# A change to a kernel

A Trainium2 kernel in raw Bass. Each change is traced through the code before it is run; then its result is given, and at the end why.

## The inputs

From the reference program:

~~~python
kernel_name = 'mk_metaformer_d1_conv_nhwc128_9d13c5'
~~~

The reference program's inputs, by name, type and shape:

~~~text
x: float32 [4, 256, 128, 128]
L0_conv_wq: float32 [256, 256]
L0_conv_wk: float32 [256, 256]
L0_conv_wv: float32 [256, 256]
L0_conv_wo: float32 [256, 256]
L0_conv_rq: float32 [16, 16, 128, 128]
L0_conv_rk: float32 [16, 16, 128, 128]
L0_conv_rv: float32 [16, 16, 128, 128]
L0_conv_Gq: float32 [16, 1, 1, 1]
L0_conv_Gk: float32 [16, 1, 1, 1]
L0_conv_Gv1: float32 [16, 1, 1, 1]
L0_conv_Gv2: float32 [16, 1, 1, 1]
L0_ffn_gate_w: float32 [64, 128]
L0_ffn_gate_b: float32 [64]
L0_ffn_weight1: float32 [64, 129, 512]
L0_ffn_weight2: float32 [64, 513, 128]
~~~

## The kernel

This version passes the check below. Parts that the changes do not touch are left out, as marked.

~~~python
from contextlib import ExitStack
import concourse.bass as bass
from concourse import mybir
P = 128
ALU = mybir.AluOpType
ACT = mybir.ActivationFunctionType
BF16 = mybir.dt.bfloat16
F32 = mybir.dt.float32
U32 = mybir.dt.uint32
AX_X = mybir.AxisListType.X
N, C, H, W = 4, 256, 128, 128
NH = 16
HD = C // NH
PIX = H * W
CHALF = C // P
EXPERTS, TOPK, HID = 64, 8, 512
CONV_EPS, TOKEN_EPS = 1e-6, 1e-5
ROOT = float(C) ** -0.25
BANK = 512
class Scope:
    def __init__(self, nc, ctx, phase):
        self.nc, self.ctx, self.phase = nc, ctx, phase
    def sb(self, name, shape, dt=F32):
        return self.ctx.enter_context(self.nc.sbuf_tensor(f"{self.phase}_{name}", shape, dt))
    def ps(self, name, shape, dt=F32):
        return self.ctx.enter_context(self.nc.psum_tensor(f"{self.phase}_{name}", shape, dt))
    def sem(self, name):
        return self.ctx.enter_context(self.nc.semaphore(f"{self.phase}_{name}"))
# ... lines 29 to 49 left out
        rv_loaded = [s.sem(f"rv_loaded{u}") for u in range(2)]
# ... lines 51 to 77 left out
        def _(act):
            with act.Fori(0, NH // 2) as i:
                for u in range(2):
                    act.wait_ge(rv_copied, 4 * (2 * i + u) + 8)
                    act.dma_start(d["rv_t"][bass.ds(2 * i + u, 1)].rearrange("h w x -> (h w) x"),
                                  rv_out[u][:, :, :].rearrange("w j c -> w (j c)")).then_inc(rv_stored[u], 16)
            for u in range(2):
                act.wait_ge(rv_stored[u], 16 * (NH // 2 + 1))
# ... lines 86 to 112 left out
        def _(pool):
            make_identity(pool, ident, ident_zero, ident_ready)
# ... lines 115 to 134 left out
ROWS = 8
CHUNK = ROWS * W
NCHUNK = N * PIX // CHUNK
GROUPS = CHALF * ROWS
class LayerNorm:
    TICKS = 8
# ... lines 141 to 187 left out
def project(nc, d):
    with ExitStack() as ctx:
        s = Scope(nc, ctx, "proj")
        TILES = 8
# ... lines 192 to 204 left out
        v_done, v_read = s.sem("v_done"), s.sem("v_read")
        stored = [s.sem(f"stored{u}") for u in range(2)]
        v_stored = [s.sem(f"v_stored{u}") for u in range(2)]
# ... lines 208 to 228 left out
                def normalise(m, v):
                    dve.wait_ge(x_loaded[v], 16 * m + 32 - 16 * v)
                    ln.mean_of(dve, x[v][:, :, :], m)
                    ln.centre(dve, x[v][:, :, :], m).then_inc(centred, 1)
                    ln.variance(dve, m)
                    dve.wait_ge(v_done, 4 * m + 4)
                    ln.scale(dve, xn[v][:, :, :].rearrange("c a (i w) -> c (a i) w", w=W), m).then_inc(xn_ready, 1)
# ... lines 236 to 254 left out
                def store(m, v):
                    act.wait_ge(qk_read, TILES * m + TILES + 4)
                    act.dma_start(d["qk"][:, bass.ds(m * CHUNK, CHUNK)].rearrange("(t o) x -> o t x", t=4), qk_out[v][:, :, :]).then_inc(stored[v], 16)
                    act.wait_ge(v_read, 4 * m + 8)
                    act.dma_start(d["v_t"][:, :, bass.ds(m * ROWS, ROWS), :].rearrange("h w i c -> w h (i c)"),
                                  v_out[v][:, :, :, :].rearrange("w h i c -> w h (i c)")).then_inc(v_stored[v], 16)
# ... lines 261 to 307 left out
IU = 64
HU = H // IU
UPH = N * HU
UNITS = NH * UPH
G = 4
JG = W // G
JB = BANK // IU
ROUNDS = JG // JB
PR = 8
PIECES = IU // PR
FILLS = IU // 16
QROWS = 32
QUARTERS = IU // QROWS
JT = 4 * JB
TILES_R = JG // JT
STORES_R = W // JT
def attend(nc, d):
    with ExitStack() as ctx:
        s = Scope(nc, ctx, "att")
        rs = s.sb("rs", [P, JG, W])
        gain = s.sb("gain", [P, 1])
        qk = s.sb("qk", [P, IU, JG])
        own_q = [s.sb(f"own_q{b}", [P, QROWS // G, W]) for b in range(2)]
        own_k = [s.sb(f"own_k{b}", [P, QROWS // G, W]) for b in range(2)]
        rv = s.sb("rv", [P, W, HD])
        vt = s.sb("vt", [P, IU, HD])
        scores = [s.sb(f"scores{v}", [P, IU, W]) for v in range(2)]
        att_v = [s.sb(f"att_v{b}", [P, 4, W]) for b in range(2)]
        att_r = s.sb("att_r", [P, IU, JT])
        negmax, total, inverse = ([s.sb(f"{n}{v}", [P, IU]) for v in range(2)] for n in ("negmax", "total", "inverse"))
        ps = s.ps("ps", [P, 8, BANK])
        rs_loaded, gain_loaded, rs_ready, qk_loaded, rv_loaded, v_loaded = (s.sem(n) for n in ("rs_loaded", "gain_loaded", "rs_ready", "qk_loaded", "rv_loaded", "v_loaded"))
        own_loaded = [s.sem(f"own_loaded{b}") for b in range(2)]
        rel_done, own_done, rel_read, added = (s.sem(n) for n in ("rel_done", "own_done", "rel_read", "added"))
        maxed, exped, summed, inverted, normed = (s.sem(n) for n in ("maxed", "exped", "summed", "inverted", "normed"))
        v_done, r_done, v_read, r_read = (s.sem(n) for n in ("v_done", "r_done", "v_read", "r_read"))
        v_stored = [s.sem(f"v_stored{b}") for b in range(2)]
        r_stored = s.sem("r_stored")
        block = ctx.enter_context(nc.Block())
        def steps(eng, step):
            step(0, 0, True, False, False)
            step(1, 1, True, True, False)
            with eng.Fori(1, UNITS // 2) as i:
                for v in range(2):
                    step(2 * i + v, v, True, True)
            step(UNITS, 0, False, True)
        def later(eng, semaphore, value):
            if not (isinstance(value, int) and value <= 0):
                eng.wait_ge(semaphore, value)
        @block.sync
        def _(sp):
            tables = (d["rq"], d["rk"])
            att_v_out = d["att_v"].rearrange("n c (i w) -> n c i w", w=W)
            def load_relative(h, u):
                later(sp, rel_done, ROUNDS * u)
                for g in range(G):
                    for t in range(2):
                        at = slice(32 * g + HD * t, 32 * g + HD * t + HD)
                        sp.dma_start(rs[at, :, :].rearrange("c j w -> c (j w)"),
                                     tables[t][:, bass.ds(h, 1), g * JG:(g + 1) * JG, :].rearrange("c h j w -> (c h) (j w)")).then_inc(rs_loaded, 16)
                        sp.dma_start(gain[at, :], d["gain_t"][t, bass.ds(h, 1)].to_broadcast([HD, 1])).then_inc(gain_loaded, 16)
            def load_qk(h, k, u):
                later(sp, rel_done, ROUNDS * u)
                pixel = (k // HU) * PIX + (k % HU) * IU * W
                for g in range(G):
                    sp.dma_start(qk[32 * g:32 * g + 32, :, :],
                                 d["qk"][bass.ds(h * 32, 32), pixel:pixel + IU * W].rearrange("r (i w) -> r i w", w=W)[:, :, g * JG:(g + 1) * JG]).then_inc(qk_loaded, 16)
            def load_own(h, k, u, q):
                later(sp, own_done, PIECES * u + (q - 1) * (PIECES // QUARTERS))
                pixel = (k // HU) * PIX + (k % HU) * IU * W + q * QROWS * W
                for t, tile in ((0, own_q), (1, own_k)):
                    for g in range(G):
                        rows = d["qk"][bass.ds(h * 32 + t * HD, HD), pixel:pixel + QROWS * W].rearrange("r (a x) -> r a x", a=QROWS // 16)
                        sp.dma_start(tile[q % 2][32 * g:32 * g + HD, :, :].rearrange("r (a i) w -> r a (i w)", i=4),
                                     rows[:, :, 4 * g * W:(4 * g + 4) * W]).then_inc(own_loaded[q % 2], 16)
            def load_v(h, k, u):
                later(sp, v_done, FILLS * u)
                row = (k // HU) * H + (k % HU) * IU
                sp.dma_start(vt[:, :, :].rearrange("w i c -> w (i c)"),
                             d["v_t"][bass.ds(h, 1), :, row:row + IU, :].rearrange("h w i c -> (h w) (i c)")).then_inc(v_loaded, 16)
            def load_rv(h, u):
                later(sp, r_done, FILLS * u)
                sp.dma_start(rv[:, :, :].rearrange("w j c -> w (j c)"), d["rv_t"][bass.ds(h, 1)].rearrange("h w x -> (h w) x")).then_inc(rv_loaded, 16)
            def store_v(h, k, u, b):
                sp.wait_ge(v_read, FILLS * u + b + 1)
                n, row = k // HU, (k % HU) * IU + 16 * b
                for g in range(G):
                    sp.dma_start(att_v_out[n, bass.ds(h * HD, HD), row:row + 16, :].rearrange("c (r g) w -> c r g w", g=G)[:, :, g, :],
                                 att_v[b % 2][32 * g:32 * g + HD, :, :]).then_inc(v_stored[b % 2], 16)
            def store_r(h, k, u, b):
                sp.wait_ge(r_read, FILLS * u + 4 * b + 4)
                n, row = k // HU, (k % HU) * IU
                for g in range(G):
                    sp.dma_start(d["att_r"][n, bass.ds(h * HD, HD), g * TILES_R + b, row:row + IU, :], att_r[32 * g:32 * g + HD, :, :]).then_inc(r_stored, 16)
            def unit(h, k, u, first, last):
                nh, nk = (h, k + 1) if k + 1 < UPH else (h + 1, 0)
                ph, pk = (h, k - 1) if k else (h - 1, UPH - 1)
                if not last:
                    if k == UPH - 1:
                        load_relative(nh, u + 1)
                    load_qk(nh, nk, u + 1)
                for q in range(QUARTERS):
                    if q + 2 < QUARTERS:
                        load_own(h, k, u, q + 2)
                    elif not last:
                        load_own(nh, nk, u + 1, q + 2 - QUARTERS)
                    if not first:
                        for b in range(q * PIECES // QUARTERS, min(FILLS, (q + 1) * PIECES // QUARTERS)):
                            store_v(ph, pk, u - 1, b)
                load_v(h, k, u - 1)
                if not first:
                    for b in range(TILES_R):
                        store_r(ph, pk, u - 1, b)
                if k == 0:
                    load_rv(h, u - 1)
            load_relative(0, 0)
            load_qk(0, 0, 0)
            for q in range(2):
                load_own(0, 0, 0, q)
            for k in range(UPH):
                unit(0, k, k, k == 0, False)
            with sp.Fori(1, NH - 1) as h:
                for k in range(UPH):
                    unit(h, k, UPH * h + k, False, False)
            for k in range(UPH):
                unit(NH - 1, k, UPH * (NH - 1) + k, False, k == UPH - 1)
            for b in range(FILLS):
                store_v(NH - 1, UPH - 1, UNITS - 1, b)
            for b in range(TILES_R):
                store_r(NH - 1, UPH - 1, UNITS - 1, b)
            for b in range(2):
                sp.wait_ge(v_stored[b], 64 * (FILLS // 2) * UNITS)
            sp.wait_ge(r_stored, 64 * TILES_R * UNITS)
        @block.tensor
        def _(pe):
            def relative(u, t):
                if t == 0:
                    pe.wait_ge(rs_ready, u // UPH + 1)
                    pe.wait_ge(qk_loaded, 64 * u + 64)
                    later(pe, added, PIECES * u)
                elif t == 1:
                    later(pe, r_read, FILLS * (u - 1))
                    later(pe, v_read, FILLS * (u - 1))
                else:
                    pe.wait_ge(rel_read, ROUNDS * u + t - 1)
                for jj in range(JB):
                    for g in range(G):
                        last = pe.matmul(ps[:, 4 * (t % 2) + g, jj * IU:(jj + 1) * IU], rs[32 * g:32 * g + 32, t * JB + jj, :],
                                         qk[32 * g:32 * g + 32, :, t * JB + jj], start=True, stop=True, tile_position=(32 * g, 0))
                last.then_inc(rel_done, 1)
            def own_scores(u, p):
                q = p // (PIECES // QUARTERS)
                if p % (PIECES // QUARTERS) == 0:
                    pe.wait_ge(own_loaded[q % 2], 128 * ((QUARTERS // 2) * u + q // 2 + 1))
                if p < 2:
                    pe.wait_ge(rel_read, ROUNDS * u + ROUNDS - 1)
                else:
                    pe.wait_ge(added, PIECES * u + p - 1)
                for r in range(4):
                    for gg in range(2):
                        g = 2 * (p % 2) + gg
                        at = ((p % (PIECES // QUARTERS)) // 2) * 4 + r
                        last = pe.matmul(ps[:, g, r * W:(r + 1) * W], own_k[q % 2][32 * g:32 * g + HD, at, :], own_q[q % 2][32 * g:32 * g + HD, at, :],
                                         start=True, stop=True, tile_position=(32 * g, 0))
                last.then_inc(own_done, 1)
            def sums_with_v(u, v, b):
                if b == 0:
                    pe.wait_ge(v_loaded, 16 * u + 16)
                if b < 4 and isinstance(u, int) and u == UNITS - 1:
                    pe.wait_ge(r_read, FILLS * u)
                elif b < 4:
                    pe.wait_ge(rel_read, ROUNDS * (u + 2))
                else:
                    pe.wait_ge(v_read, FILLS * u + b - 3)
                pe.wait_ge(normed, PIECES * u + 2 * b + 2)
                for r in range(4):
                    for g in range(G):
                        i = 16 * b + 4 * r + g
                        last = pe.matmul(ps[32 * g:32 * g + HD, 4 + b % 4, r * W:(r + 1) * W], vt[:, i, :], scores[v][:, i, :],
                                         start=True, stop=True, tile_position=(0, 32 * g))
                last.then_inc(v_done, 1)
            def sums_with_r(u, v, b):
                if b == 0:
                    pe.wait_ge(rv_loaded, (u // UPH) * 16 + 16)
                    pe.wait_ge(normed, PIECES * u + PIECES)
                if b < 4:
                    pe.wait_ge(v_read, FILLS * u + FILLS - 3 + b)
                else:
                    pe.wait_ge(r_read, FILLS * u + b - 3)
                for jj in range(JB):
                    for g in range(G):
                        last = pe.matmul(ps[32 * g:32 * g + HD, 4 + b % 4, jj * IU:(jj + 1) * IU], rv[:, g * JG + b * JB + jj, :], scores[v][:, :, g * JG + b * JB + jj],
                                         start=True, stop=True, tile_position=(0, 32 * g))
                last.then_inc(r_done, 1)
            def step(u, v, now, before, second=True):
                if now:
                    for t in range(ROUNDS):
                        relative(u, t)
                for p in range(PIECES):
                    if now:
                        own_scores(u, p)
                    if before and 1 <= p <= FILLS:
                        sums_with_v(u - 1, 1 - v, p - 1)
                    if before and p >= FILLS:
                        sums_with_r(u - 1, 1 - v, p - FILLS)
            steps(pe, step)
        @block.scalar
        def _(act):
            def read_relative(u, v, t):
                act.wait_ge(rel_done, ROUNDS * u + t + 1)
                if t == 0:
                    later(act, r_done, FILLS * (u - 1))
                for gg in range(2):
                    last = act.activation(scores[v][:, :, :].rearrange("w i (g j) -> w i g j", g=G)[:, :, 2 * gg:2 * gg + 2, t * JB:(t + 1) * JB],
                                          ps[:, 4 * (t % 2) + 2 * gg:4 * (t % 2) + 2 * gg + 2, :].rearrange("w g (j i) -> w i g j", i=IU), ACT.Copy)
                last.then_inc(rel_read, 1)
            def exp_piece(u, v, p):
                act.wait_ge(maxed, PIECES * u + p + 1)
                for r in range(PR):
                    i = p * PR + r
                    last = act.activation(scores[v][:, i, :], scores[v][:, i, :], ACT.Exp, bias=negmax[v][:, i:i + 1])
                last.then_inc(exped, 1)
            def read_r(u, b):
                act.wait_ge(r_done, FILLS * u + b + 1)
                if b % 4 == 0:
                    later(act, r_stored, 64 * (TILES_R * u + b // 4))
                act.activation(att_r[:, :, (b % 4) * JB:(b % 4 + 1) * JB], ps[:, 4 + b % 4, :].rearrange("p (j i) -> p i j", i=IU), ACT.Copy).then_inc(r_read, 1)
            LATE = 1
            def step(u, v, now, before, second=True):
                for t in range(ROUNDS):
                    if now:
                        read_relative(u, v, t)
                    if before and t == 1:
                        for p in range(PIECES - LATE, PIECES):
                            exp_piece(u - 1, 1 - v, p)
                for p in range(PIECES - LATE):
                    if now:
                        exp_piece(u, v, p)
                    if before and p >= PIECES - FILLS + 1:
                        read_r(u - 1, p - (PIECES - FILLS + 1))
                if before:
                    for b in range(FILLS - LATE - 1, FILLS):
                        read_r(u - 1, b)
            steps(act, step)
        @block.vector
        def _(dve):
            def sums(u, v, p):
                rows = slice(p * PR, (p + 1) * PR)
                dve.wait_ge(exped, PIECES * u + p + 1)
                dve.tensor_reduce(total[v][:, rows], scores[v][:, rows, :], AX_X, ALU.add).then_inc(summed, 1)
                dve.wait_ge(summed, PIECES * u + p + 1)
                dve.reciprocal(inverse[v][:, rows], total[v][:, rows]).then_inc(inverted, 1)
            def read_v(u, b):
                dve.wait_ge(v_done, FILLS * u + b + 1)
                later(dve, v_stored[b % 2], 64 * ((FILLS // 2) * u + b // 2))
                dve.tensor_copy(att_v[b % 2][:, :, :].rearrange("p r w -> p (r w)"), ps[:, 4 + b % 4, :]).then_inc(v_read, 1)
            def add(u, v, p):
                rows = slice(p * PR, (p + 1) * PR)
                dve.wait_ge(own_done, PIECES * u + p + 1)
                if p == 0:
                    dve.wait_ge(rel_read, ROUNDS * u + ROUNDS)
                dve.tensor_tensor(scores[v][:, rows, :], ps[:, 2 * (p % 2):2 * (p % 2) + 2, :].rearrange("w b (i j) -> w (b i) j", j=W), scores[v][:, rows, :], ALU.add).then_inc(added, 1)
            def largest(u, v, p):
                rows = slice(p * PR, (p + 1) * PR)
                dve.wait_ge(added, PIECES * u + p + 1)
                dve.tensor_reduce(negmax[v][:, rows], scores[v][:, rows, :], AX_X, ALU.max, negate=True).then_inc(maxed, 1)
            EARLY = PIECES // 8
            def step(u, v, now, before, second=True):
                for p in range(PIECES):
                    if now:
                        add(u, v, p)
                        if p:
                            largest(u, v, p - 1)
                    if before and 2 <= p < FILLS + 2:
                        read_v(u - 1, p - 2)
                    if now and p >= PIECES - EARLY:
                        sums(u, v, p - (PIECES - EARLY))
                if now:
                    largest(u, v, PIECES - 1)
                    for p in range(EARLY, PIECES):
                        sums(u, v, p)
            steps(dve, step)
        @block.gpsimd
        def _(pool):
            def scale_relative(h):
                pool.wait_ge(rs_loaded, 128 * h + 128)
                pool.wait_ge(gain_loaded, 128 * h + 128)
                pool.tensor_tensor(rs[:, :, :], rs[:, :, :], gain[:, :].unsqueeze(2).broadcast_to([P, JG, W]), ALU.mult).then_inc(rs_ready, 1)
            def normalise(u, v, p):
                rows = slice(p * PR, (p + 1) * PR)
                pool.wait_ge(inverted, PIECES * u + p + 1)
                pool.tensor_tensor(scores[v][:, rows, :], scores[v][:, rows, :], inverse[v][:, rows].unsqueeze(2).broadcast_to([P, PR, W]),
                                   ALU.mult).then_inc(normed, 1)
            def head(h, last):
                for k in range(UPH):
                    for p in range(PIECES):
                        if k == UPH - 1 and p == PIECES // 2 and not last:
                            scale_relative(h + 1)
                        normalise(UPH * h + k, k % 2, p)
            scale_relative(0)
# ... lines 608 to 610 left out
def combine(nc, d):
    with ExitStack() as ctx:
        s = Scope(nc, ctx, "comb")
        PER = H // ROWS
# ... lines 615 to 643 left out
        DMAS = 2 + 2 + 2
        def images(eng, body, after=None):
# ... lines 646 to 678 left out
        def _(pool):
            make_identity(pool, ident, ident_zero, ident_ready)
            pool.sem_inc(att_ready, 4)
            with pool.Fori(0, N * PER // 2) as i:
                for u in range(2):
                    k = 2 * i + u
                    pool.wait_ge(loaded[u], i * 16 * DMAS + 16 * DMAS)
                    pool.wait_ge(y_done, 4 * k + 4)
                    for a in range(CHALF):
                        pool.tensor_tensor(att[u][:, a, :].rearrange("c (i g j) -> c i g j", i=ROWS, g=STORES_R),
                                           sum_v[u][:, a, :].rearrange("c (i g j) -> c i g j", i=ROWS, g=STORES_R),
                                           sum_r[u][:, a].rearrange("c g i j -> c i g j"), ALU.add).then_inc(att_ready, 1)
# ... lines 691 to 807 left out
SLOTS = N * TOPK // 2
COLS = TOPK // 2
TOKENS = N * C * H
SKIP = 2 * TOKENS
def experts(nc, d):
    with ExitStack() as ctx:
        s = Scope(nc, ctx, "exp")
        GE = 8
        HC = HID // P
# ... lines 817 to 835 left out
        rows = s.sb("rows", [P, SLOTS, W])
# ... lines 837 to 841 left out
        earlier = s.sb("earlier", [P, COLS, COLS * P])
# ... lines 843 to 908 left out
        def _(dve):
# ... lines 910 to 986 left out
            GROUPS_E = EXPERTS // GE
# ... lines 988 to 1006 left out
        def _(act):
            act.wait_ge(m["offs"], 3)
            act.activation(expo[:, :, :], off[:, :, :], ACT.Exp).then_inc(m["expd"], 1)
            ln.square(act, m["centred"], 1)
            ln.root(act, 0)
            with act.Fori(0, EXPERTS // GE // 2) as i:
                for u in range(2):
                    act.wait_ge(m["hid_biased"], 2 * i + u + 1)
                    act.activation(hid[u][:, :, :], hid_in[u][:, :, :], ACT.Gelu).then_inc(m["hid_ready"], 1)
# ... lines 1016 to 1065 left out
PHASES = (prepare, project, attend, combine, experts)
def build(nc, d, phases=PHASES):
    def scratch(name, shape, dt=F32):
        d[name] = nc.dram_tensor(name, shape, dt, kind="Internal").ap()
# ... lines 1070 to 1081 left out
_INS = ["x", "L0_conv_wq", "L0_conv_wk", "L0_conv_wv", "L0_conv_wo", "L0_conv_rq", "L0_conv_rk", "L0_conv_rv",
        "L0_conv_Gq", "L0_conv_Gk", "L0_conv_Gv1", "L0_conv_Gv2",
        "L0_ffn_gate_w", "L0_ffn_gate_b", "L0_ffn_weight1", "L0_ffn_weight2"]
def kernel(**inputs):
# ... lines 1086 to 1091 left out
    for name in _INS:
# ... lines 1093 to 1095 left out
        d[short] = nc.dram_tensor(f"in_{name}_dram", a.shape, _mybir.dt.from_np(a.dtype), kind="ExternalInput").ap()
    d["out"] = nc.dram_tensor("out_0_dram", (N, C, H, W), F32, kind="ExternalOutput").ap()
# ... lines 1098 to 1101 left out
~~~

## The check

Each version is built for the chip and then run in the instruction-level simulator with its race detector on. The run must end, and the outputs must be finite and agree with the reference within bounds. A version can fail by a data race, a semaphore race, a deadlock, NaN or inf, wrong values, a read of memory that it has not written, or a refusal by the build. The simulator fills memory that was never written with NaN and refuses most reads of bytes that still belong to an earlier tile.

## Change 1, to the kernel above

~~~diff
--- before.py
+++ after.py
@@ -309,6 +309,7 @@
 HU = H // IU
 UPH = N * HU
 UNITS = NH * UPH
+BUFS = 4
 G = 4
 JG = W // G
 JB = BANK // IU
@@ -316,210 +317,242 @@
 PR = 8
 PIECES = IU // PR
 FILLS = IU // 16
-QROWS = 32
-QUARTERS = IU // QROWS
-JT = 4 * JB
-TILES_R = JG // JT
+HROWS = IU // 2
+JT = JG
 STORES_R = W // JT
 def attend(nc, d):
     with ExitStack() as ctx:
         s = Scope(nc, ctx, "att")
         rs = s.sb("rs", [P, JG, W])
         gain = s.sb("gain", [P, 1])
-        qk = s.sb("qk", [P, IU, JG])
-        own_q = [s.sb(f"own_q{b}", [P, QROWS // G, W]) for b in range(2)]
-        own_k = [s.sb(f"own_k{b}", [P, QROWS // G, W]) for b in range(2)]
+        qk = [s.sb(f"qk{b}", [P, IU, JG]) for b in range(2)]
+        own = [s.sb(f"own{b}", [P, 2, HROWS // G, W]) for b in range(2)]
         rv = s.sb("rv", [P, W, HD])
         vt = s.sb("vt", [P, IU, HD])
-        scores = [s.sb(f"scores{v}", [P, IU, W]) for v in range(2)]
-        att_v = [s.sb(f"att_v{b}", [P, 4, W]) for b in range(2)]
+        scores = [s.sb(f"scores{v}", [P, IU, W]) for v in range(BUFS)]
+        att_v = s.sb("att_v", [P, FILLS, 4, W])
         att_r = s.sb("att_r", [P, IU, JT])
-        negmax, total, inverse = ([s.sb(f"{n}{v}", [P, IU]) for v in range(2)] for n in ("negmax", "total", "inverse"))
+        negmax, total, inverse = ([s.sb(f"{n}{v}", [P, IU]) for v in range(BUFS)] for n in ("negmax", "total", "inverse"))
         ps = s.ps("ps", [P, 8, BANK])
-        rs_loaded, gain_loaded, rs_ready, qk_loaded, rv_loaded, v_loaded = (s.sem(n) for n in ("rs_loaded", "gain_loaded", "rs_ready", "qk_loaded", "rv_loaded", "v_loaded"))
+        rs_loaded = [s.sem(f"rs_loaded{a}") for a in range(2)]
+        rs_ready = [s.sem(f"rs_ready{a}") for a in range(2)]
+        qk_loaded = [s.sem(f"qk_loaded{b}") for b in range(2)]
         own_loaded = [s.sem(f"own_loaded{b}") for b in range(2)]
+        gain_loaded, rv_loaded, v_loaded = (s.sem(n) for n in ("gain_loaded", "rv_loaded", "v_loaded"))
         rel_done, own_done, rel_read, added = (s.sem(n) for n in ("rel_done", "own_done", "rel_read", "added"))
         maxed, exped, summed, inverted, normed = (s.sem(n) for n in ("maxed", "exped", "summed", "inverted", "normed"))
-        v_done, r_done, v_read, r_read = (s.sem(n) for n in ("v_done", "r_done", "v_read", "r_read"))
-        v_stored = [s.sem(f"v_stored{b}") for b in range(2)]
-        r_stored = s.sem("r_stored")
+        v_done, r_done, v_read_act, v_read_dve, r_read = (s.sem(n) for n in ("v_done", "r_done", "v_read_act", "v_read_dve", "r_read"))
+        v_stored, r_stored = s.sem("v_stored"), s.sem("r_stored")
         block = ctx.enter_context(nc.Block())
-        def steps(eng, step):
-            step(0, 0, True, False, False)
-            step(1, 1, True, True, False)
-            with eng.Fori(1, UNITS // 2) as i:
-                for v in range(2):
-                    step(2 * i + v, v, True, True)
-            step(UNITS, 0, False, True)
         def later(eng, semaphore, value):
             if not (isinstance(value, int) and value <= 0):
                 eng.wait_ge(semaphore, value)
+        def units(eng, unit):
+            for u in range(BUFS):
+                unit(u, u, u == 0, False, False)
+            with eng.Fori(1, UNITS // BUFS - 1) as i:
+                for v in range(BUFS):
+                    unit(BUFS * i + v, v, False, False, False)
+            for v in range(BUFS):
+                unit(UNITS - BUFS + v, v, False, v == BUFS - 1, False)
+            unit(UNITS, 0, False, True, True)
         @block.sync
         def _(sp):
             tables = (d["rq"], d["rk"])
             att_v_out = d["att_v"].rearrange("n c (i w) -> n c i w", w=W)
-            def load_relative(h, u):
-                later(sp, rel_done, ROUNDS * u)
+            def load_relative(h, a):
                 for g in range(G):
                     for t in range(2):
                         at = slice(32 * g + HD * t, 32 * g + HD * t + HD)
-                        sp.dma_start(rs[at, :, :].rearrange("c j w -> c (j w)"),
-                                     tables[t][:, bass.ds(h, 1), g * JG:(g + 1) * JG, :].rearrange("c h j w -> (c h) (j w)")).then_inc(rs_loaded, 16)
+                        j = g * JG + a * (JG // 2)
+                        sp.dma_start(rs[at, a * (JG // 2):(a + 1) * (JG // 2), :].rearrange("c j w -> c (j w)"),
+                                     tables[t][:, bass.ds(h, 1), j:j + JG // 2, :].rearrange("c h j w -> (c h) (j w)")).then_inc(rs_loaded[a], 16)
+            def load_gain(h):
+                for g in range(G):
+                    for t in range(2):
+                        at = slice(32 * g + HD * t, 32 * g + HD * t + HD)
                         sp.dma_start(gain[at, :], d["gain_t"][t, bass.ds(h, 1)].to_broadcast([HD, 1])).then_inc(gain_loaded, 16)
-            def load_qk(h, k, u):
-                later(sp, rel_done, ROUNDS * u)
+            def load_qk(h, k):
                 pixel = (k // HU) * PIX + (k % HU) * IU * W
                 for g in range(G):
-                    sp.dma_start(qk[32 * g:32 * g + 32, :, :],
-                                 d["qk"][bass.ds(h * 32, 32), pixel:pixel + IU * W].rearrange("r (i w) -> r i w", w=W)[:, :, g * JG:(g + 1) * JG]).then_inc(qk_loaded, 16)
-            def load_own(h, k, u, q):
-                later(sp, own_done, PIECES * u + (q - 1) * (PIECES // QUARTERS))
-                pixel = (k // HU) * PIX + (k % HU) * IU * W + q * QROWS * W
-                for t, tile in ((0, own_q), (1, own_k)):
+                    sp.dma_start(qk[k % 2][32 * g:32 * g + 32, :, :],
+                                 d["qk"][bass.ds(h * 32, 32), pixel:pixel + IU * W].rearrange("r (i w) -> r i w", w=W)[:, :, g * JG:(g + 1) * JG]).then_inc(qk_loaded[k % 2], 16)
+            def load_own(h, k, half):
+                pixel = (k // HU) * PIX + (k % HU) * IU * W + half * HROWS * W
+                for t in range(2):
                     for g in range(G):
-                        rows = d["qk"][bass.ds(h * 32 + t * HD, HD), pixel:pixel + QROWS * W].rearrange("r (a x) -> r a x", a=QROWS // 16)
-                        sp.dma_start(tile[q % 2][32 * g:32 * g + HD, :, :].rearrange("r (a i) w -> r a (i w)", i=4),
-                                     rows[:, :, 4 * g * W:(4 * g + 4) * W]).then_inc(own_loaded[q % 2], 16)
-            def load_v(h, k, u):
-                later(sp, v_done, FILLS * u)
+                        rows = d["qk"][bass.ds(h * 32 + t * HD, HD), pixel:pixel + HROWS * W].rearrange("r (a x) -> r a x", a=HROWS // 16)
+                        sp.dma_start(own[half][32 * g:32 * g + HD, t, :, :].rearrange("r (a i) w -> r a (i w)", i=4),
+                                     rows[:, :, 4 * g * W:(4 * g + 4) * W]).then_inc(own_loaded[half], 16)
+            def load_v(h, k):
                 row = (k // HU) * H + (k % HU) * IU
                 sp.dma_start(vt[:, :, :].rearrange("w i c -> w (i c)"),
                              d["v_t"][bass.ds(h, 1), :, row:row + IU, :].rearrange("h w i c -> (h w) (i c)")).then_inc(v_loaded, 16)
-            def load_rv(h, u):
-                later(sp, r_done, FILLS * u)
+            def load_rv(h):
                 sp.dma_start(rv[:, :, :].rearrange("w j c -> w (j c)"), d["rv_t"][bass.ds(h, 1)].rearrange("h w x -> (h w) x")).then_inc(rv_loaded, 16)
-            def store_v(h, k, u, b):
-                sp.wait_ge(v_read, FILLS * u + b + 1)
-                n, row = k // HU, (k % HU) * IU + 16 * b
+            def store(h, k, u):
+                n, row = k // HU, (k % HU) * IU
+                sp.wait_ge(v_read_act, 2 * u + 2)
+                sp.wait_ge(v_read_dve, 2 * u + 2)
                 for g in range(G):
-                    sp.dma_start(att_v_out[n, bass.ds(h * HD, HD), row:row + 16, :].rearrange("c (r g) w -> c r g w", g=G)[:, :, g, :],
-                                 att_v[b % 2][32 * g:32 * g + HD, :, :]).then_inc(v_stored[b % 2], 16)
-            def store_r(h, k, u, b):
-                sp.wait_ge(r_read, FILLS * u + 4 * b + 4)
-                n, row = k // HU, (k % HU) * IU
+                    sp.dma_start(att_v_out[n, bass.ds(h * HD, HD), row:row + IU, :].rearrange("c (x g) w -> c x g w", g=G)[:, :, g, :],
+                                 att_v[32 * g:32 * g + HD, :, :, :].rearrange("c b r w -> c (b r) w")).then_inc(v_stored, 16)
+                sp.wait_ge(r_read, FILLS * u + FILLS)
                 for g in range(G):
-                    sp.dma_start(d["att_r"][n, bass.ds(h * HD, HD), g * TILES_R + b, row:row + IU, :], att_r[32 * g:32 * g + HD, :, :]).then_inc(r_stored, 16)
-            def unit(h, k, u, first, last):
-                nh, nk = (h, k + 1) if k + 1 < UPH else (h + 1, 0)
-                ph, pk = (h, k - 1) if k else (h - 1, UPH - 1)
-                if not last:
-                    if k == UPH - 1:
-                        load_relative(nh, u + 1)
-                    load_qk(nh, nk, u + 1)
-                for q in range(QUARTERS):
-                    if q + 2 < QUARTERS:
-                        load_own(h, k, u, q + 2)
-                    elif not last:
-                        load_own(nh, nk, u + 1, q + 2 - QUARTERS)
-                    if not first:
-                        for b in range(q * PIECES // QUARTERS, min(FILLS, (q + 1) * PIECES // QUARTERS)):
-                            store_v(ph, pk, u - 1, b)
-                load_v(h, k, u - 1)
-                if not first:
-                    for b in range(TILES_R):
-                        store_r(ph, pk, u - 1, b)
-                if k == 0:
-                    load_rv(h, u - 1)
-            load_relative(0, 0)
-            load_qk(0, 0, 0)
-            for q in range(2):
-                load_own(0, 0, 0, q)
+                    sp.dma_start(d["att_r"][n, bass.ds(h * HD, HD), g, row:row + IU, :], att_r[32 * g:32 * g + HD, :, :]).then_inc(r_stored, 16)
+            def before(h, k, ago):
+                return (h, k - ago) if k >= ago else (h - 1, k - ago + UPH)
+            def after(h, k, ahead):
+                return (h, k + ahead) if k + ahead < UPH else (h + 1, k + ahead - UPH)
+            def unit(h, k, u, started, left):
+                if started >= 1:
+                    sp.wait_ge(own_done, PIECES * u)
+                    load_own(h, k, 1)
+                if started >= 2:
+                    store(*before(h, k, 2), u - 2)
+                if started >= 1:
+                    ph, pk = before(h, k, 1)
+                    later(sp, v_done, FILLS * (u - 1))
+                    load_v(ph, pk)
+                    if pk == 0:
+                        later(sp, r_done, FILLS * (u - 1))
+                        load_rv(ph)
+                if left >= 2:
+                    sp.wait_ge(rel_done, ROUNDS * u + ROUNDS)
+                    load_qk(*after(h, k, 2))
+                fresh = left >= 2 and k == UPH - 2
+                if fresh:
+                    load_gain(h + 1)
+                    sp.wait_ge(rel_done, ROUNDS * u + ROUNDS + ROUNDS // 2)
+                    load_relative(h + 1, 0)
+                if left >= 1:
+                    sp.wait_ge(own_done, PIECES * u + PIECES // 2)
+                    load_own(*after(h, k, 1), 0)
+                if fresh:
+                    sp.wait_ge(rel_done, ROUNDS * u + 2 * ROUNDS)
+                    load_relative(h + 1, 1)
+            load_gain(0)
+            for a in range(2):
+                load_relative(0, a)
+            for k in range(2):
+                load_qk(0, k)
+            for half in range(2):
+                load_own(0, 0, half)
             for k in range(UPH):
-                unit(0, k, k, k == 0, False)
+                unit(0, k, k, k, 2)
             with sp.Fori(1, NH - 1) as h:
                 for k in range(UPH):
-                    unit(h, k, UPH * h + k, False, False)
+                    unit(h, k, UPH * h + k, 2, 2)
             for k in range(UPH):
-                unit(NH - 1, k, UPH * (NH - 1) + k, False, k == UPH - 1)
-            for b in range(FILLS):
-                store_v(NH - 1, UPH - 1, UNITS - 1, b)
-            for b in range(TILES_R):
-                store_r(NH - 1, UPH - 1, UNITS - 1, b)
-            for b in range(2):
-                sp.wait_ge(v_stored[b], 64 * (FILLS // 2) * UNITS)
-            sp.wait_ge(r_stored, 64 * TILES_R * UNITS)
+                unit(NH - 1, k, UPH * (NH - 1) + k, 2, UPH - 1 - k)
+            store(NH - 1, UPH - 2, UNITS - 2)
+            sp.wait_ge(v_done, FILLS * (UNITS - 1))
+            load_v(NH - 1, UPH - 1)
+            store(NH - 1, UPH - 1, UNITS - 1)
+            sp.wait_ge(v_stored, 64 * UNITS)
+            sp.wait_ge(r_stored, 64 * UNITS)
         @block.tensor
         def _(pe):
-            def relative(u, t):
+            def relative(u, b, t):
                 if t == 0:
-                    pe.wait_ge(rs_ready, u // UPH + 1)
-                    pe.wait_ge(qk_loaded, 64 * u + 64)
-                    later(pe, added, PIECES * u)
-                elif t == 1:
-                    later(pe, r_read, FILLS * (u - 1))
-                    later(pe, v_read, FILLS * (u - 1))
+                    pe.wait_ge(qk_loaded[b], 64 * (u // 2) + 64)
+                    later(pe, r_read, FILLS * (u - 2))
+                    later(pe, v_read_act, 2 * (u - 2))
+                    later(pe, v_read_dve, 2 * (u - 2))
                 else:
-                    pe.wait_ge(rel_read, ROUNDS * u + t - 1)
+                    pe.wait_ge(rel_read, ROUNDS * u + t)
+                if t % (ROUNDS // 2) == 0:
+                    pe.wait_ge(rs_ready[t // (ROUNDS // 2)], u // UPH + 1)
                 for jj in range(JB):
                     for g in range(G):
-                        last = pe.matmul(ps[:, 4 * (t % 2) + g, jj * IU:(jj + 1) * IU], rs[32 * g:32 * g + 32, t * JB + jj, :],
-                                         qk[32 * g:32 * g + 32, :, t * JB + jj], start=True, stop=True, tile_position=(32 * g, 0))
+                        last = pe.matmul(ps[:, 4 + g, jj * IU:(jj + 1) * IU], rs[32 * g:32 * g + 32, t * JB + jj, :],
+                                         qk[b][32 * g:32 * g + 32, :, t * JB + jj], start=True, stop=True, tile_position=(32 * g, 0))
                 last.then_inc(rel_done, 1)
             def own_scores(u, p):
-                q = p // (PIECES // QUARTERS)
-                if p % (PIECES // QUARTERS) == 0:
-                    pe.wait_ge(own_loaded[q % 2], 128 * ((QUARTERS // 2) * u + q // 2 + 1))
-                if p < 2:
-                    pe.wait_ge(rel_read, ROUNDS * u + ROUNDS - 1)
-                else:
-                    pe.wait_ge(added, PIECES * u + p - 1)
+                half, block16 = p // (PIECES // 2), (p % (PIECES // 2)) // 2
+                if p % (PIECES // 2) == 0:
+                    pe.wait_ge(own_loaded[half], 128 * u + 128)
+                later(pe, added, PIECES * u + p - 1)
                 for r in range(4):
                     for gg in range(2):
                         g = 2 * (p % 2) + gg
-                        at = ((p % (PIECES // QUARTERS)) // 2) * 4 + r
-                        last = pe.matmul(ps[:, g, r * W:(r + 1) * W], own_k[q % 2][32 * g:32 * g + HD, at, :], own_q[q % 2][32 * g:32 * g + HD, at, :],
+                        at = block16 * 4 + r
+                        last = pe.matmul(ps[:, g, r * W:(r + 1) * W], own[half][32 * g:32 * g + HD, 1, at, :], own[half][32 * g:32 * g + HD, 0, at, :],
                                          start=True, stop=True, tile_position=(32 * g, 0))
                 last.then_inc(own_done, 1)
-            def sums_with_v(u, v, b):
+            def sums_with_v(u, v, b, bank):
                 if b == 0:
                     pe.wait_ge(v_loaded, 16 * u + 16)
-                if b < 4 and isinstance(u, int) and u == UNITS - 1:
-                    pe.wait_ge(r_read, FILLS * u)
-                elif b < 4:
-                    pe.wait_ge(rel_read, ROUNDS * (u + 2))
-                else:
-                    pe.wait_ge(v_read, FILLS * u + b - 3)
                 pe.wait_ge(normed, PIECES * u + 2 * b + 2)
                 for r in range(4):
                     for g in range(G):
                         i = 16 * b + 4 * r + g
-                        last = pe.matmul(ps[32 * g:32 * g + HD, 4 + b % 4, r * W:(r + 1) * W], vt[:, i, :], scores[v][:, i, :],
+                        last = pe.matmul(ps[32 * g:32 * g + HD, bank, r * W:(r + 1) * W], vt[:, i, :], scores[v][:, i, :],
                                          start=True, stop=True, tile_position=(0, 32 * g))
                 last.then_inc(v_done, 1)
-            def sums_with_r(u, v, b):
+            def sums_with_r(u, v, b, bank):
                 if b == 0:
                     pe.wait_ge(rv_loaded, (u // UPH) * 16 + 16)
                     pe.wait_ge(normed, PIECES * u + PIECES)
-                if b < 4:
-                    pe.wait_ge(v_read, FILLS * u + FILLS - 3 + b)
-                else:
-                    pe.wait_ge(r_read, FILLS * u + b - 3)
                 for jj in range(JB):
                     for g in range(G):
-                        last = pe.matmul(ps[32 * g:32 * g + HD, 4 + b % 4, jj * IU:(jj + 1) * IU], rv[:, g * JG + b * JB + jj, :], scores[v][:, :, g * JG + b * JB + jj],
+                        last = pe.matmul(ps[32 * g:32 * g + HD, bank, jj * IU:(jj + 1) * IU], rv[:, g * JG + b * JB + jj, :], scores[v][:, :, g * JG + b * JB + jj],
                                          start=True, stop=True, tile_position=(0, 32 * g))
                 last.then_inc(r_done, 1)
-            def step(u, v, now, before, second=True):
-                if now:
-                    for t in range(ROUNDS):
-                        relative(u, t)
-                for p in range(PIECES):
-                    if now:
-                        own_scores(u, p)
-                    if before and 1 <= p <= FILLS:
-                        sums_with_v(u - 1, 1 - v, p - 1)
-                    if before and p >= FILLS:
-                        sums_with_r(u - 1, 1 - v, p - FILLS)
-            steps(pe, step)
+            def unit(u, v, first, last, gone):
+                ahead, o = not last, (v + 1) % 2
+                if not gone:
+                    own_scores(u, 0)
+                    if first:
+                        pe.wait_ge(rel_read, ROUNDS)
+                    if ahead:
+                        relative(u + 1, o, 0)
+                    own_scores(u, 1)
+                    if ahead:
+                        relative(u + 1, o, 1)
+                    own_scores(u, 2)
+                    own_scores(u, 3)
+                    if ahead:
+                        relative(u + 1, o, 2)
+                    own_scores(u, 4)
+                    own_scores(u, 5)
+                    if ahead:
+                        relative(u + 1, o, 3)
+                    own_scores(u, 6)
+                    own_scores(u, 7)
+                if not first:
+                    b = (v - 1) % BUFS
+                    if ahead:
+                        pe.wait_ge(rel_read, ROUNDS * (u + 2))
+                    else:
+                        pe.wait_ge(v_read_act, 2 * (u - 1))
+                        pe.wait_ge(v_read_dve, 2 * (u - 1))
+                        pe.wait_ge(r_read, FILLS * (u - 1))
+                    sums_with_v(u - 1, b, 0, 4)
+                    sums_with_r(u - 1, b, 0, 5)
+                    sums_with_r(u - 1, b, 1, 6)
+                    sums_with_v(u - 1, b, 1, 7)
+                    pe.wait_ge(v_read_act, 2 * (u - 1) + 1)
+                    sums_with_v(u - 1, b, 2, 4)
+                    pe.wait_ge(r_read, FILLS * (u - 1) + 1)
+                    sums_with_r(u - 1, b, 2, 5)
+                    pe.wait_ge(r_read, FILLS * (u - 1) + 2)
+                    sums_with_r(u - 1, b, 3, 6)
+                    pe.wait_ge(v_read_dve, 2 * (u - 1) + 1)
+                    sums_with_v(u - 1, b, 3, 7)
+            for t in range(ROUNDS):
+                relative(0, 0, t)
+            units(pe, unit)
         @block.scalar
         def _(act):
             def read_relative(u, v, t):
                 act.wait_ge(rel_done, ROUNDS * u + t + 1)
                 if t == 0:
-                    later(act, r_done, FILLS * (u - 1))
+                    later(act, r_done, FILLS * (u - BUFS + 1))
+                    later(act, v_done, FILLS * (u - BUFS + 1))
                 for gg in range(2):
                     last = act.activation(scores[v][:, :, :].rearrange("w i (g j) -> w i g j", g=G)[:, :, 2 * gg:2 * gg + 2, t * JB:(t + 1) * JB],
-                                          ps[:, 4 * (t % 2) + 2 * gg:4 * (t % 2) + 2 * gg + 2, :].rearrange("w g (j i) -> w i g j", i=IU), ACT.Copy)
+                                          ps[:, 4 + 2 * gg:4 + 2 * gg + 2, :].rearrange("w g (j i) -> w i g j", i=IU), ACT.Copy)
                 last.then_inc(rel_read, 1)
             def exp_piece(u, v, p):
                 act.wait_ge(maxed, PIECES * u + p + 1)
@@ -527,28 +560,53 @@
                     i = p * PR + r
                     last = act.activation(scores[v][:, i, :], scores[v][:, i, :], ACT.Exp, bias=negmax[v][:, i:i + 1])
                 last.then_inc(exped, 1)
-            def read_r(u, b):
+            def read_v(u, b, bank):
+                act.wait_ge(v_done, FILLS * u + b + 1)
+                if b == 0:
+                    later(act, v_stored, 64 * u)
+                act.activation(att_v[:, b].rearrange("p r w -> p (r w)"), ps[:, bank, :], ACT.Copy).then_inc(v_read_act, 1)
+            def read_r(u, b, bank):
                 act.wait_ge(r_done, FILLS * u + b + 1)
-                if b % 4 == 0:
-                    later(act, r_stored, 64 * (TILES_R * u + b // 4))
-                act.activation(att_r[:, :, (b % 4) * JB:(b % 4 + 1) * JB], ps[:, 4 + b % 4, :].rearrange("p (j i) -> p i j", i=IU), ACT.Copy).then_inc(r_read, 1)
-            LATE = 1
-            def step(u, v, now, before, second=True):
-                for t in range(ROUNDS):
-                    if now:
-                        read_relative(u, v, t)
-                    if before and t == 1:
-                        for p in range(PIECES - LATE, PIECES):
-                            exp_piece(u - 1, 1 - v, p)
-                for p in range(PIECES - LATE):
-                    if now:
-                        exp_piece(u, v, p)
-                    if before and p >= PIECES - FILLS + 1:
-                        read_r(u - 1, p - (PIECES - FILLS + 1))
-                if before:
-                    for b in range(FILLS - LATE - 1, FILLS):
-                        read_r(u - 1, b)
-            steps(act, step)
+                if b == 0:
+                    later(act, r_stored, 64 * u)
+                act.activation(att_r[:, :, b * JB:(b + 1) * JB], ps[:, bank, :].rearrange("p (j i) -> p i j", i=IU), ACT.Copy).then_inc(r_read, 1)
+            def unit(u, v, first, last, gone):
+                b, o = (v - 1) % BUFS, (v + 1) % BUFS
+                if not first:
+                    exp_piece(u - 1, b, 6)
+                if not last:
+                    read_relative(u + 1, o, 0)
+                if not first:
+                    exp_piece(u - 1, b, 7)
+                if not last:
+                    read_relative(u + 1, o, 1)
+                if not gone:
+                    exp_piece(u, v, 0)
+                if not last:
+                    read_relative(u + 1, o, 2)
+                if not gone:
+                    exp_piece(u, v, 1)
+                if not last:
+                    read_relative(u + 1, o, 3)
+                if not gone:
+                    exp_piece(u, v, 2)
+                    exp_piece(u, v, 3)
+                if not first:
+                    read_v(u - 1, 0, 4)
+                    read_r(u - 1, 0, 5)
+                if not gone:
+                    exp_piece(u, v, 4)
+                if not first:
+                    read_r(u - 1, 1, 6)
+                    read_v(u - 1, 2, 4)
+                if not gone:
+                    exp_piece(u, v, 5)
+                if not first:
+                    read_r(u - 1, 2, 5)
+                    read_r(u - 1, 3, 6)
+            for t in range(ROUNDS):
+                read_relative(0, 0, t)
+            units(act, unit)
         @block.vector
         def _(dve):
             def sums(u, v, p):
@@ -557,10 +615,11 @@
                 dve.tensor_reduce(total[v][:, rows], scores[v][:, rows, :], AX_X, ALU.add).then_inc(summed, 1)
                 dve.wait_ge(summed, PIECES * u + p + 1)
                 dve.reciprocal(inverse[v][:, rows], total[v][:, rows]).then_inc(inverted, 1)
-            def read_v(u, b):
+            def read_v(u, b, bank):
                 dve.wait_ge(v_done, FILLS * u + b + 1)
-                later(dve, v_stored[b % 2], 64 * ((FILLS // 2) * u + b // 2))
-                dve.tensor_copy(att_v[b % 2][:, :, :].rearrange("p r w -> p (r w)"), ps[:, 4 + b % 4, :]).then_inc(v_read, 1)
+                if b == 1:
+                    later(dve, v_stored, 64 * u)
+                dve.tensor_copy(att_v[:, b].rearrange("p r w -> p (r w)"), ps[:, bank, :]).then_inc(v_read_dve, 1)
             def add(u, v, p):
                 rows = slice(p * PR, (p + 1) * PR)
                 dve.wait_ge(own_done, PIECES * u + p + 1)
@@ -571,28 +630,54 @@
                 rows = slice(p * PR, (p + 1) * PR)
                 dve.wait_ge(added, PIECES * u + p + 1)
                 dve.tensor_reduce(negmax[v][:, rows], scores[v][:, rows, :], AX_X, ALU.max, negate=True).then_inc(maxed, 1)
-            EARLY = PIECES // 8
-            def step(u, v, now, before, second=True):
-                for p in range(PIECES):
-                    if now:
-                        add(u, v, p)
-                        if p:
-                            largest(u, v, p - 1)
-                    if before and 2 <= p < FILLS + 2:
-                        read_v(u - 1, p - 2)
-                    if now and p >= PIECES - EARLY:
-                        sums(u, v, p - (PIECES - EARLY))
-                if now:
-                    largest(u, v, PIECES - 1)
-                    for p in range(EARLY, PIECES):
-                        sums(u, v, p)
-            steps(dve, step)
+            def unit(u, v, first, last, gone):
+                b = (v - 1) % BUFS
+                if not first:
+                    sums(u - 1, b, 4)
+                if not gone:
+                    add(u, v, 0)
+                    add(u, v, 1)
+                if not first:
+                    sums(u - 1, b, 5)
+                if not gone:
+                    largest(u, v, 0)
+                    add(u, v, 2)
+                if not first:
+                    sums(u - 1, b, 6)
+                if not gone:
+                    add(u, v, 3)
+                    largest(u, v, 1)
+                    add(u, v, 4)
+                if not first:
+                    sums(u - 1, b, 7)
+                if not gone:
+                    add(u, v, 5)
+                    largest(u, v, 2)
+                    sums(u, v, 0)
+                    largest(u, v, 3)
+                    sums(u, v, 1)
+                    largest(u, v, 4)
+                    add(u, v, 6)
+                    add(u, v, 7)
+                    largest(u, v, 5)
+                    largest(u, v, 6)
+                if not first:
+                    read_v(u - 1, 1, 7)
+                if not gone:
+                    sums(u, v, 2)
+                    sums(u, v, 3)
+                if not first:
+                    read_v(u - 1, 3, 7)
+                if not gone:
+                    largest(u, v, 7)
+            units(dve, unit)
         @block.gpsimd
         def _(pool):
-            def scale_relative(h):
-                pool.wait_ge(rs_loaded, 128 * h + 128)
+            def scale_relative(h, a):
+                half = slice(a * (JG // 2), (a + 1) * (JG // 2))
+                pool.wait_ge(rs_loaded[a], 128 * h + 128)
                 pool.wait_ge(gain_loaded, 128 * h + 128)
-                pool.tensor_tensor(rs[:, :, :], rs[:, :, :], gain[:, :].unsqueeze(2).broadcast_to([P, JG, W]), ALU.mult).then_inc(rs_ready, 1)
+                pool.tensor_tensor(rs[:, half, :], rs[:, half, :], gain[:, :].unsqueeze(2).broadcast_to([P, JG // 2, W]), ALU.mult).then_inc(rs_ready[a], 1)
             def normalise(u, v, p):
                 rows = slice(p * PR, (p + 1) * PR)
                 pool.wait_ge(inverted, PIECES * u + p + 1)
@@ -601,10 +686,11 @@
             def head(h, last):
                 for k in range(UPH):
                     for p in range(PIECES):
-                        if k == UPH - 1 and p == PIECES // 2 and not last:
-                            scale_relative(h + 1)
-                        normalise(UPH * h + k, k % 2, p)
-            scale_relative(0)
+                        if k == UPH - 2 and not last and p in (2, 4):
+                            scale_relative(h + 1, p // 2 - 1)
+                        normalise(UPH * h + k, k % BUFS, p)
+            for a in range(2):
+                scale_relative(0, a)
             with pool.Fori(0, NH - 1) as h:
                 head(h, False)
             head(NH - 1, True)
~~~

### Trace

1. The diff, in order.
 - Constants: `BUFS = 4`, `HROWS = 32`, `JT = JG`; `QROWS`, `QUARTERS`, `TILES_R` go.
 - Buffers: two `qk`, two `own` halves holding q and k, four `scores`/`negmax`/`total`/`inverse`, one `att_v` [P,4,4,W].
 - Semaphores: `rs_loaded`, `rs_ready`, `qk_loaded` in pairs; `v_read` split into `v_read_act` and `v_read_dve`; single `v_stored`.
 - `steps` becomes `units`: units 0..3, a Fori for 4..123, then 124..127, then a closing 128.
 - Sync: `rs` loaded in halves, `store` whole units two behind.
 - Tensor: `relative` always in banks 4..7, one unit ahead; own scores in banks 0..3; sums in banks 4..7.
 - Scalar: `read_relative` one unit ahead, reads of v blocks 0 and 2 and all r.
 - Vector: new order, v blocks 1 and 3. Pool: `rs` scaled in halves at `k == UPH - 2`.

2. Numbers: UPH = 8, UNITS = 128, JG = 32, JB = 8, ROUNDS = 4, PIECES = 8, FILLS = 4. The old `JT` was 32 and `TILES_R` 1, so the `att_r` layout is the same. Left-out lines of `combine` could use a removed name; the printed ones use `STORES_R`, which stays.

3. Space, per partition: rs 16384, gain 4, qk 16384, own 16384, rv 8192, vt 4096, scores 131072, att_v 8192, att_r 8192, small ones 12 × 256 = 3072. The sum is 211972 bytes. The Trainium skill's SBUF page gives 224 − 16, about 208 KiB. About 850 bytes remain, enough for padding of `gain`. It fits, narrowly.

4. Do the load counts match? Each `own` half gets 2 × 4 DMAs, 128 per unit, against `128 * u + 128`. `qk_loaded[b]` gets 64 every second unit, against `64 * (u // 2) + 64`: unit 2 needs 128 on buffer 0. Each `rs` half gets 128 per head. Later loads into a slot wait on `own_done`, `rel_done` or `v_done`, so no two loads of one slot share a count in flight. Counts agree.

5. Are the addresses kept? `own[half][..., 1, at, :]` is k and index 0 is q, as `load_own` writes with t. In `store`, row 16b + 4r + g equals 4x + g with x = 4b + r, matching `"c b r w -> c (b r) w"`. Sums leave partitions 16..31 of each quadrant alone, but `relative` wrote all 128 partitions of banks 4..7 earlier, so full-bank copies read written data.

6. Can scores slots be overwritten early? `read_relative(u', ...)` waits `r_done` and `v_done` at 4(u' − 3), thus unit u' − 4 is finished. That also orders Pool's reads of `inverse`, since the tensor engine waited for `normed`. This closes.

7. Own banks 0..3: `later(pe, added, PIECES * u + p - 1)` gives own(u,p) the add two pieces back. For u = 1, p = 0 it is 7, the add of piece 6 in banks 0 and 1. Those banks are safe.

8. Sums at a middle unit, u = 8, `ahead` true: `pe.wait_ge(rel_read, ROUNDS * (u + 2))` is 40, so all rounds of unit 9 have been read from banks 4..7. Then v0→4, r0→5, r1→6, v1→7; v2 waits `v_read_act` 15, r2 `r_read` 29, r3 30, v3 `v_read_dve` 15. Each reused bank has its reader's wait.
 The next unit's `relative(10, 0, 0)` waits `r_read` 32 and both v reads at 16. It has no `rel_read` wait of its own; it inherits rel_read 40 from the sums just before. So the inheritance must hold in every unit.

9. Does a cycle exist at a middle unit? r0 needs all of unit u − 1 normed, hence `sums(u - 1, b, 7)`, placed before add 5; own 7 needs add 5. Scalar's `exp_piece(u, v, 5)` needs largest 5, which Vector issues before `read_v(u - 1, 1, 7)`. Pool's scaling at k = 6 needs rel_done up to 4u + 8, reached with no normalise of unit u past piece 1. `store(u - 2)` waits only on reads of the preceding engine units. No cycle appears.

10. The tail: at u = 127 `ahead` is false and the tensor engine waits the reads of unit 125; at 128, those of unit 126. v = 0 gives b = 3, the slot of unit 127. Sync loads v for 127 after `v_done` 508. This closes.

11. The first trips, against step 8's inheritance. Before unit 0, `relative(0, 0, t)` fills banks 4..7. In unit 0, `if first: pe.wait_ge(rel_read, ROUNDS)` orders `relative(1, 1, 0)` after round 3 of unit 0. Unit 0 then issues relative(1) rounds 1, 2, 3, own 6, own 7. The sums block is under `if not first`, so its `rel_read` wait of 8 is not executed.
 Unit 1 begins with `own_scores(1, 0)` and goes to `relative(2, 0, 0)`, writing banks 4..7. Its waits: `qk_loaded[0]` 128; `r_read`, `v_read_act`, `v_read_dve` at value 0, dropped by `later`; `rs_ready[0]` 1. The `else` arm with `rel_read` is for t > 0 only.

12. Does anything else order it after Scalar's `read_relative(1, 1, 3)`, which reads those banks? `own_scores(1, 0)` waits added 7 and `own_loaded[0]` 256. The load follows own_done 4, before relative(1,3) is even issued, and `load_qk(0, 2)` follows rel_done 4. Added 7 is `add(0, 0, 6)`; the Vector queue before it holds `sums(0, 0, 1)`, which waits exped 2. Scalar's order is `exp_piece(u, v, 1)`, then `read_relative(u + 1, o, 3)`, then `exp_piece(u, v, 2)`. Exped 2 therefore proves only the instruction before round 3's read. `sums(u, v, 2)`, which would prove the read, comes after add 7 and is not covered by added 7. own_done 7 lies behind rel_done 8 but says nothing about the reader.
 So the matmuls of `relative(2, 0, 0)` into banks 4..7 and the activations reading round 3 of unit 1 have no ordering path. The Trainium skill's PSUM page says that a tensor write against a Scalar read of one bank and quadrant must be guarded by a semaphore.

13. Is it repeated? From unit 1 on, the sums wait runs, so relative(3) and later are ordered. The hole is once, at unit 1. Vector's slow run-up to add 6 may often let the read finish first, so values may survive; the missing order remains.

14. Weighing: no certain deadlock, wrong count or illegal operand appears. The one fault is the unordered write of banks 4..7 in unit 1 against the round 3 read of unit 1, which a race detector is expected to report as a data race. The narrow SBUF fit is the lesser risk.

Verdict before the run: it fails with a data race (chance of passing: 10 in 100).

### Result

The version failed with a data race.

~~~text
PsumBankConflict: PSUM bank conflict (core 0): PE WRITE(att_ps) and the earlier Activation READ(att_ps) both use PSUM bank 4, partitions 0-31, and nothing orders them: the earlier instruction is Activation instruction #1071 and engine PE is only synchronized with Activation instructions through #1070.
Prior Instruction I-8434 : ACT Activation wait:S[att_rel_done]>=8 out=[dt.float32@att_scores1_set+24:[[8192, 128], [128, 64], [32, 2], [1, 8]]] in=[dt.float32@att_ps_set+2048:[[4096, 128], [1, 64], [64, 16]], 0, 1, 0] func=ActivationFunctionType.Copy 
Current Instruction I-3516 :  PE Matmult wait:S[att_rs_ready0]>=1 out=[dt.float32@att_ps_set+2048:[[4096, 128], [1, 64]]] in=[dt.float32@att_qk0_set:[[2048, 32], [32, 64]], dt.float32@att_rs_set:[[4096, 32], [1, 128]]] start_tensor_calc=True stop_tensor_calc=True tile_size=(32, 128) tile_position=(0, 0) 
~~~

## Trying a fix

Steps 11 and 12 found this: the PE write into bank 4 is `relative(2, 0, 0)`, and Activation #1071, waiting `att_rel_done` 8, is the round 3 read of unit 1. PE needs `rel_read` 8 there; `if first` supplies only 4, in unit 0.

~~~diff
--- before.py
+++ after.py
@@ -504,6 +504,6 @@
                 if not gone:
                     own_scores(u, 0)
-                    if first:
-                        pe.wait_ge(rel_read, ROUNDS)
+                    if ahead:
+                        pe.wait_ge(rel_read, ROUNDS * (u + 1))
                     if ahead:
                         relative(u + 1, o, 0)
~~~

Before `relative(u + 1, o, 0)` the tensor engine now waits for all rounds of unit u: 4 in unit 0, 8 in unit 1, and a count already reached later. Scalar's round 3 read of unit 1 needs only `maxed` 2, which unit 0's issued work supplies, so no cycle arises. No space or increments are added. The remaining risk is a fault hidden behind the first, in the tail or in left-out lines. Chance of passing: 84 in 100.

The patched version passed the check.

The pass confirms the added order for the build and simulator; the patched version was not run on a chip. The patch cures the fault. Its wait is new only in unit 1, where it holds `relative(2, 0, 0)` and what the tensor engine issues after it; from unit 2 on the sums block of the unit before has already waited for the same count. The forecast's "needs only `maxed` 2" is too narrow: that read also waits `rel_done` 8. A `rel_read` wait in the `t == 0` branch of `relative` is another place.

## Why change 1 failed

The deciding rule, from the Trainium skill's PSUM page, is that a tensor write and a ScalarE read in one bank and quadrant must be guarded by a semaphore. In the kernel before the change, `relative` at t = 0 waited `added` 8u, and `add` waited `rel_read` at p = 0, so all rounds of the unit before had been read.

By the same page such a collision raises an error and can return wrong data, so on a chip the run could end with an error or wrong values if the two overlap (not run).

The trace in hindsight. The trace's verdict was right. Step 12 decided it: exped 2 "proves only the instruction before round 3's read". Step 11 supplied the skipped sums wait and the zero thresholds. Both steps hold.

Step 13 is right that the hole occurs once: unit 1's sums wait for rel_read 12 before `relative(3, ...)`. Its remark on Vector's timing is a guess, and step 2 leaves `combine` to left-out lines. Step 4's list of the counts that later loads wait on is incomplete: `load_rv` waits on `r_done`.

The pass of the patched version bears out, for the build and simulator, the fit of step 3 and the absence of a cycle in step 9. The run showed no second fault.

To carry over. When a producer is moved one unit ahead and its bank-reuse wait is inherited from a block that the first unit skips, list the waits met in units 0 and 1 by number, and check that they reach the last read of the shared PSUM banks rather than the instruction before it.
